# A change to a kernel

A Trainium2 kernel in raw Bass. Each change is traced through the code before it is run; then its result is given, and at the end why.

## The inputs

The reference program's inputs, by name, type and shape:

~~~text
x: float32 [64, 256, 256]
ctx_768: float32 [64, 120, 192]
L0_xattn_Wq: float32 [256, 256]
L0_xattn_Wk: float32 [192, 256]
L0_xattn_Wv: float32 [192, 256]
L0_xattn_Wo: float32 [256, 256]
L0_xattn_bo: float32 [256]
L0_ffn_ln1_g: float32 [256]
L0_ffn_ln1_b: float32 [256]
L0_ffn_w1: float32 [1024, 256]
L0_ffn_b1: float32 [1024]
L0_ffn_ln2_g: float32 [1024]
L0_ffn_ln2_b: float32 [1024]
L0_ffn_w2: float32 [256, 1024]
L0_ffn_b2: float32 [256]
~~~

## The kernel

This version passes the check below. Parts that the changes do not touch are left out, as marked.

~~~python
from contextlib import ExitStack
import numpy as np
import concourse.bass as bass
from concourse import mybir
P = 128
ALU = mybir.AluOpType
ACT = mybir.ActivationFunctionType
AX = mybir.AxisListType
F32 = mybir.dt.float32
F16 = mybir.dt.float16
BF16 = mybir.dt.bfloat16
HEADS = 8
# ... lines 13 to 15 left out
MAGIC = 12582912.0
# ... lines 17 to 19 left out
def live(b, n):
    return not isinstance(b, int) or 0 <= b < n
def after(eng, sem, count):
    if not (isinstance(count, int) and count <= 0):
        eng.wait_ge(sem, count)
def steps(eng, first, last, skew_first, skew_last, body, unroll=2, aside={}):
    skew_last -= (skew_last - skew_first) % unroll
    for i in range(first, skew_first):
        body(i, i % unroll)
        if i in aside:
            aside[i]()
    with eng.Fori(skew_first, skew_last - unroll + 1, unroll) as i:
        for n in range(unroll):
            body(i + n, n)
    for i in range(skew_last, last):
        body(i, i % unroll)
        if i in aside:
            aside[i]()
def xattn_ffn(nc, x, x_t, ctx_t_in, wq, wk, wv, wo, bo, ln1_g, ln1_b, w1, b1, ln2_g, ln2_b, w2, b2, out):
    NB, ROWS, D = x.shape
    KV = ctx_t_in.shape[3]
    F = w1.shape[2]
    T = ROWS // P
    C = D // P
    FC = F // P
# ... lines 45 to 48 left out
    NBIAS = 6
    r_rows = nc.dram_tensor("r_rows", [NB, ROWS], F32, kind="Internal").ap()
    with ExitStack() as ctx:
        def sb(name, shape, dt=F32, scope=ctx):
            return scope.enter_context(nc.sbuf_tensor(name, shape, dt))
        def sem(name):
            return ctx.enter_context(nc.semaphore(name))
# ... lines 56 to 75 left out
        w1_t = sb("w1_t", [P, C, F], BF16)
        w2_t = sb("w2_t", [P, FC, D], BF16)
        w_mean = sb("w_mean", [P, 2])
        bias_mov = sb("bias_mov", [NBIAS, F], BF16)
# ... lines 80 to 86 left out
        h_dq = sb("h_dq", [P, NB, T])
        bias_row = sb("bias_row", [P, NB, T, NBIAS], BF16)
        wq_load = sem("wq_load")
        s_load = sem("s_load")
# ... lines 91 to 96 stand in the diff
        s_id = sem("s_id")
        s_map = sem("s_map")
        s_head = sem("s_head")
        wq_sum = sem("wq_sum")
        wq_centred = sem("wq_centred")
# ... lines 102 to 107 stand in the diff
        xt_loaded = [sem(f"xt_loaded{p}") for p in range(2)]
# ... lines 109 to 115 stand in the diff
        r_chain = sem("r_chain")
        r_done = sem("r_done")
# ... lines 118 to 148 left out
        hq_done = sem("hq_done")
# ... lines 150 to 166 left out
        x_r = sb("x_r", [P, 2, T])
# ... lines 168 to 194 left out
        h_inv = sb("h_inv", [P, NB, T])
        h_res = sb("h_res", [P, NB, T])
        h_res2 = sb("h_res2", [P, NB, T])
        table = sb("table", [P, 1])
# ... lines 199 to 204 stand in the diff
        u_ps = sem("u_ps")
        gelu_done = sem("gelu_done")
# ... lines 207 to 228 left out
        w1_raw = sb("w1_raw", [P, C, F], scope=early_mem)
        w2_raw = sb("w2_raw", [P, FC, D], scope=early_mem)
        b1_row = sb("b1_row", [1, F], scope=early_mem)
        b1_part = sb("b1_part", [1, 3, F], BF16, scope=early_mem)
        wq_sb = sb("wq_sb", [P, C, D], scope=early_mem)
        w_abs = sb("w_abs", [P, 2, 2], scope=early_mem)
        w_inv = sb("w_inv", [P, 2], scope=early_mem)
        early_mem.close()
        ffn_mem = ctx.enter_context(ExitStack())
        g2_bc = sb("g2_bc", [P, F], scope=ffn_mem)
        b2n_bc = sb("b2n_bc", [P, F], scope=ffn_mem)
        h_t = sb("h_t", [P, 2, T, C, P], BF16, scope=ffn_mem)
        bias_st = sb("bias_st", [NBIAS, 2, T, P], BF16, scope=ffn_mem)
        g = sb("g", [P, 2, T, F], scope=ffn_mem)
        gn = sb("gn", [P, 2, T, F], scope=ffn_mem)
# ... lines 244 to 253 left out
        g_dev = sb("g_dev", [P, T, F], BF16, scope=ffn_mem)
# ... lines 255 to 260 left out
        biast_p = bank[3][0:NBIAS, 512 - 2 * P:512].rearrange("p (t n) -> p t n", t=T)
        u_p = [pair_a.rearrange("p a n -> p (a n)"), pair_b.rearrange("p a n -> p (a n)")]
# ... lines 263 to 269 stand in the diff
        with nc.Block() as block:
            @block.sync
            def _(sp):
                def load_rows():
# ... lines 274 to 280 stand in the diff
                    raw, src = ((w1_raw, w1), (w2_raw, w2))[n // 4]
                    sp.dma_start(raw[:, :, :].rearrange("p a n -> p (a n)")[:, part],
# ... lines 283 to 289 stand in the diff
                    sp.dma_start(wo_sb[:, :, :], wo.rearrange("(c p) n -> p c n", p=P)).then_inc(s_load, 16)
                    sp.dma_start(bo_bc[:, :], bo.rearrange("(a n) -> a n", a=1).to_broadcast([P, D])).then_inc(s_load, 16)
                def load_gains():
                    sp.wait_ge(x_ssq, NB * T)
# ... lines 294 to 300 stand in the diff
                    b = i + 3
                    if live(b, NB):
                        after(sp, q_done, b - 1)
                        sp.dma_start(ctx_t[:, q, :, :], ctx_t_in[b]).then_inc(ctx_loaded[q], 16)
                        after(sp, h_centred, b - 5)
                        sp.dma_start(xt[:, q, :, :], x_t[b]).then_inc(xt_loaded[q], 16)
                    b = i + 5
# ... lines 308 to 317 stand in the diff
                            sp.wait_ge(h_centred, b - 3)
                        after(sp, x1_stored[r], (b - r) * 4)
                        sp.dma_start(xr[:, r, :, :], x[b].rearrange("(t p) n -> p t n", p=P)).then_inc(xr_loaded[r], 16)
                    b, r = i - 2, (n + 2) % 4
                    if live(b, NB):
                        sp.wait_ge(x1_done, b + 1)
# ... lines 324 to 330 stand in the diff
                    sp.wait_ge(x1_stored[r], NB * 4)
                sp.wait_ge(bias_load, 16 * NBIAS)
            @block.gpsimd
            def _(pool):
# ... lines 335 to 339 left out
                for m, value in ((neg_half, -0.5), (eps_t, LN_EPS), (inv_d3, 1.0 / D ** 3), (inv_f3, 1.0 / F ** 3)):
# ... lines 341 to 352 left out
                                       fill=SUM_SCALE, base=-n, pattern=[[-SR, C * T], [-32, HC], [0, 32]],
                                       channel_multiplier=1).then_inc(s_map, 1)
# ... lines 355 to 374 stand in the diff
                    pool.tensor_copy(h_dq[:, b, :], h_cl[:, q, :])
                    for t in range(T):
                        last = pool.tensor_scalar(h[:, r, t, :], h[:, r, t, :], h_qs[:, q, t:t + 1], MAGIC,
                                                  ALU.mult, ALU.add)
                    last.then_inc(hq_done, 1)
                def attn(i, n):
                    p, q = n % 2, 1 - n % 2
                    b = i + 3
                    if live(b, NB):
                        pool.wait_ge(x_ssq, b * T + T)
                        pool.tensor_tensor(x_var[:, q, :], x_dev[:, q, :], inv_d3[:, :], ALU.mult).then_inc(r_chain, 1)
# ... lines 386 to 392 stand in the diff
                        pool.wait_ge(xr_loaded[r], (b - r) * 4 + 16)
                        pool.tensor_tensor(xr[:, r, :, :], xr[:, r, :, :], bo_bc[:, :].unsqueeze(1).to_broadcast([P, T, D]),
                                           ALU.add).then_inc(xr_done, 1)
# ... lines 396 to 403 left out
                def ffn(j, n):
                    p, q = n % 2, 1 - n % 2
                    r3 = (n + 3) % 4
                    b = j - 1
                    if live(b, NB):
                        pool.wait_ge(gqs_done, b + 1)
                        if live(j, NB):
                            pool.wait_ge(g_affine, j * T + T)
                        after(pool, out_done, (b - 3) * T)
                        pool.tensor_tensor(g_dq[:, r3, :], g_cl[:, q, :], w_mean[:, 1:2].to_broadcast([P, T]),
                                           ALU.mult).then_inc(gdq_done, 1)
                        for t in range(T):
                            pool.tensor_scalar(gn[:, q, t, :], gn[:, q, t, :], g_qs[:, q, t:t + 1], MAGIC_H,
                                               ALU.mult, ALU.add).then_inc(gq_done, 1)
                    b = j + 1
                    if live(b, NB):
                        pool.wait_ge(ssq_done, b * T + T)
                        pool.tensor_tensor(g_var[:, q, :], g_ssq[:, q, :], inv_f3[:, 0:1].to_broadcast([P, T]),
                                           ALU.mult).then_inc(gr_chain, 1)
                        pool.wait_ge(gr_chain, b * 2 + 1)
                        pool.tensor_tensor(g_ve[:, q, :], g_var[:, q, :], eps_t[:, :], ALU.add).then_inc(gr_chain, 1)
                        after(pool, g_affine, j * T)
                        pool.wait_ge(gr_chain, b * 2 + 2)
                        pool.tensor_tensor(g_r[:, q, :], g_ve[:, q, :], neg_half[:, 0:T], ALU.pow).then_inc(gr_done, 1)
                    b, r = j - 3, (n + 1) % 4
                    if live(b, NB):
                        pool.wait_ge(out_done, b * T + T)
                        pool.dma_start(out[b].rearrange("(t p) n -> p t n", p=P), res[:, r, :, :],
                                       accum_op=ALU.add).then_inc(stored[r], 16)
# ... lines 433 to 436 left out
                steps(pool, A0, NB, L0, L1, attn, 4, aside)
                ffn(-1, 3)
                power(NB - 2, 2)
                ffn(0, 0)
                quantise(NB - 3, 1)
                ffn(1, 1)
                power(NB - 1, 3)
# ... lines 444 to 449 stand in the diff
                steps(pool, FFN_L0, FFN_END, FFN_L0, FFN_L1, ffn, 4)
                for r in range(4):
                    pool.wait_ge(stored[r], NB * 4)
            @block.vector
            def _(dve):
# ... lines 455 to 463 left out
                for c in range(C):
                    dve.scalar_tensor_tensor(out=wq_c[:, c, :], in0=bank[1][:, 0:D], scalar=-1.0 / D, in1=wq_sb[:, c, :],
                                             op0=ALU.mult, op1=ALU.add).then_inc(wq_centred, 1)
                dve.wait_ge(s_map, 5)
                dve.tensor_reduce(head_row[:, :], head_map[:, :, :], AX.X, ALU.add).then_inc(s_head, 1)
                dve.tensor_reduce(part_sign[:, :], part_sel[:, :], AX.X, ALU.add).then_inc(s_head, 1)
                dve.wait_ge(s_head, 2)
                dve.tensor_copy(head_sel[:, :, :], head_row[:, :].unsqueeze(2).to_broadcast([P, T * C, KV])).then_inc(s_head, 1)
                def rows_here():
# ... lines 473 to 479 stand in the diff
                def mean_magnitude():
                    dve.wait_ge(mag_sum, 1)
# ... lines 482 to 516 stand in the diff
                    b = i - 2
                    if live(b, NB):
                        dve.wait_ge(xr_done, b + 1)
                        dve.wait_ge(y_ps, b + 1)
                        dve.tensor_tensor(xr[:, r2, :, :], y_p, xr[:, r2, :, :], ALU.add).then_inc(x1_done, 1)
# ... lines 522 to 527 left out
                    if live(b, NB):
                        after(dve, split_done, b - 1)
                        dve.wait_ge(sum_ps, b + 1)
                        dve.reciprocal(inv_sum[:, q, :], sum_p).then_inc(inv_done, 1)
# ... lines 532 to 538 left out
                    if live(b, NB):
                        after(dve, spread_ps, b - 1)
                        dve.wait_ge(hi_done, b + 1)
                        dve.scalar_tensor_tensor(out=inv_part[:, q, :], in0=inv_hi[:, q, :], scalar=part_sign[:, 0:1],
                                                 in1=inv_sum[:, q, :], op0=ALU.mult, op1=ALU.add).then_inc(split_done, 1)
                    b = i - 3
                    if live(b, NB):
# ... lines 546 to 549 left out
                        for t in range(T):
                            last = dve.scalar_tensor_tensor(out=h[:, r1, t, :], in0=h[:, r1, t, :],
                                                            scalar=f_r[:, q, t:t + 1], in1=b1n_bc[:, :],
                                                            op0=ALU.mult, op1=ALU.add)
# ... lines 554 to 562 left out
                    if live(b, NB):
# ... lines 564 to 566 left out
                        dve.tensor_tensor(o_t[:, q, :, :], spread_p, o_raw[:, q, :, :], ALU.mult).then_inc(on_done, 1)
                    b = i - 2
                    if live(b, NB):
                        dve.wait_ge(x1_aggr, b + 1)
                        dve.tensor_scalar(f_ve[:, p, :], f_mv[:, p, :, 1], 1.0 + LN_EPS, LN_EPS * LN_EPS,
                                          ALU.mult, ALU.add).then_inc(f_ve_done, 1)
# ... lines 573 to 578 left out
                    if live(b, NB):
                        after(dve, hq_cast, b - 3)
                        for t in range(T):
                            last = dve.scalar_tensor_tensor(out=h[:, r2, t, :], in0=xr[:, r2, t, :],
                                                            scalar=f_mv[:, p, t, 0:1], in1=g1_bc[:, :],
                                                            op0=ALU.subtract, op1=ALU.mult)
                            if t == 0 and live(i - 3, NB):
                                after(dve, hq_done, i - 4)
                                dve.wait_ge(h_maxed, i - 2)
                                dve.tensor_scalar(h_cl[:, q, :], h_max[:, q, :], CLIP, 1.0 / QMAX,
                                                  ALU.max, ALU.mult).then_inc(h_clipped, 1)
                        last.then_inc(h_centred, 1)
                    b = i - 3
                    if live(b, NB):
                        if not live(i - 2, NB):
                            dve.wait_ge(h_maxed, b + 1)
                            dve.tensor_scalar(h_cl[:, q, :], h_max[:, q, :], CLIP, 1.0 / QMAX,
                                              ALU.max, ALU.mult).then_inc(h_clipped, 1)
                        dve.wait_ge(h_clipped, b + 1)
                        dve.reciprocal(h_qs[:, q, :], h_cl[:, q, :]).then_inc(h_scaled, 1)
                    b = i + 2
                    if live(b, NB):
# ... lines 601 to 603 left out
                        dve.tensor_tensor(q_t[:, p, :, :].rearrange("p m (t n) -> p m t n", t=T),
                                          q_p.rearrange("p m (t n) -> p m t n", t=T),
                                          r_bc[:, p, :].rearrange("p (n t) -> p t n", t=T).unsqueeze(1).to_broadcast([P, C, T, P]),
                                          ALU.mult).then_inc(q_done, 1)
                def centre(j, p):
                    dve.wait_ge(gnm_done, j + 1)
                    after(dve, gt_ps, (j - 1) * T)
                    for t in range(T):
                        dve.scalar_tensor_tensor(out=gn[:, p, t, :], in0=g[:, p, t, :], scalar=g_nm[:, p, t:t + 1],
                                                 in1=g2_bc[:, :], op0=ALU.add, op1=ALU.mult).then_inc(g_centred, 1)
                def ffn(j, n, centred=False):
                    p, q = n % 2, 1 - n % 2
                    r2 = (n + 2) % 4
                    def residual(b, t):
                        dve.wait_ge(y2_ps, b * T + T)
                        dve.wait_ge(gdq_done, b + 1)
                        if t == 0:
                            after(dve, stored[r2], (b - r2) * 4)
                        dve.scalar_tensor_tensor(out=res[:, r2, t, :], in0=y2_p[:, t, :], scalar=g_dq[:, r2, t:t + 1],
                                                 in1=b2_bc[:, :], op0=ALU.mult, op1=ALU.add).then_inc(out_done, 1)
                    if live(j, NB) and not centred:
                        centre(j, p)
                    if live(j, NB):
                        dve.wait_ge(gr_done, j + 1)
                        for t in range(T):
                            dve.wait_ge(g_centred, j * T + t + 1)
                            dve.scalar_tensor_tensor(out=gn[:, p, t, :], in0=gn[:, p, t, :], scalar=g_r[:, p, t:t + 1],
                                                     in1=b2n_bc[:, :], op0=ALU.mult, op1=ALU.add).then_inc(g_affine, 1)
                        dve.wait_ge(g_affine, j * T + T)
                        dve.tensor_reduce(g_max[:, p, :], gn[:, p, :, :], AX.X, ALU.max,
                                          apply_absolute_value=True).then_inc(g_maxed, 1)
                    if live(j - 2, NB):
                        residual(j - 2, 0)
                    if live(j, NB):
                        dve.wait_ge(g_maxed, j + 1)
                        dve.tensor_scalar(g_cl[:, p, :], g_max[:, p, :], CLIP, 1.0 / QMAX, ALU.max, ALU.mult).then_inc(g_clipped, 1)
                    if live(j - 2, NB):
                        residual(j - 2, 1)
                    if live(j, NB):
                        dve.wait_ge(g_clipped, j + 1)
                        after(dve, gq_done, (j - 1) * T)
                        dve.reciprocal(g_qs[:, p, :], g_cl[:, p, :]).then_inc(gqs_done, 1)
                def add_y(b, r):
                    dve.wait_ge(xr_done, b + 1)
                    dve.wait_ge(y_ps, b + 1)
                    dve.tensor_tensor(xr[:, r, :, :], y_p, xr[:, r, :, :], ALU.add).then_inc(x1_done, 1)
                def invert(b, r):
                    p = r % 2
                    dve.wait_ge(split_done, b - 1)
                    dve.wait_ge(sum_ps, b + 1)
                    dve.reciprocal(inv_sum[:, p, :], sum_p).then_inc(inv_done, 1)
                def split(b, r):
                    p = r % 2
                    dve.wait_ge(spread_ps, b - 1)
                    dve.wait_ge(hi_done, b + 1)
                    dve.scalar_tensor_tensor(out=inv_part[:, p, :], in0=inv_hi[:, p, :], scalar=part_sign[:, 0:1],
                                             in1=inv_sum[:, p, :], op0=ALU.mult, op1=ALU.add).then_inc(split_done, 1)
                def weigh(b, r):
                    p = r % 2
                    dve.wait_ge(y_ps, b - 1)
                    dve.wait_ge(o_done, b + 1)
                    dve.wait_ge(spread_ps, b + 1)
                    dve.tensor_tensor(o_t[:, p, :, :], spread_p, o_raw[:, p, :, :], ALU.mult).then_inc(on_done, 1)
                def statistics(b, r):
# ... lines 668 to 677 left out
                    dve.tensor_scalar(f_ve[:, p, :], f_mv[:, p, :, 1], 1.0 + LN_EPS, LN_EPS * LN_EPS,
                                      ALU.mult, ALU.add).then_inc(f_ve_done, 1)
                def centre_h(b, r):
                    p = r % 2
                    dve.wait_ge(hq_cast, b - 3)
                    for t in range(T):
                        last = dve.scalar_tensor_tensor(out=h[:, r, t, :], in0=xr[:, r, t, :],
                                                        scalar=f_mv[:, p, t, 0:1], in1=g1_bc[:, :],
                                                        op0=ALU.subtract, op1=ALU.mult)
                    last.then_inc(h_centred, 1)
                def affine_h(b, r):
# ... lines 689 to 691 left out
                    for t in range(T):
                        last = dve.scalar_tensor_tensor(out=h[:, r, t, :], in0=h[:, r, t, :],
                                                        scalar=f_r[:, p, t:t + 1], in1=b1n_bc[:, :],
                                                        op0=ALU.mult, op1=ALU.add)
# ... lines 696 to 699 left out
                    dve.wait_ge(hq_done, b - 1)
                    dve.wait_ge(h_maxed, b + 1)
                    dve.tensor_scalar(h_cl[:, p, :], h_max[:, p, :], CLIP, 1.0 / QMAX,
                                      ALU.max, ALU.mult).then_inc(h_clipped, 1)
                    dve.wait_ge(h_clipped, b + 1)
                    dve.reciprocal(h_qs[:, p, :], h_cl[:, p, :]).then_inc(h_scaled, 1)
                steps(dve, A0, NB - 1, L0, L1, attn, 4, aside)
# ... lines 707 to 710 left out
                invert(NB - 2, 2)
                split(NB - 2, 2)
                weigh(NB - 2, 2)
                dve.wait_ge(gains_loaded, 32)
# ... lines 715 to 726 stand in the diff
                statistics(NB - 1, 3)
                affine_h(NB - 2, 2)
# ... lines 729 to 735 stand in the diff
            def _(act):
                act.dma_start(wq_sb[:, :, :], wq.rearrange("(c p) n -> p c n", p=P)).then_inc(wq_load, 16)
                act.dma_start(w_kv[:, 0, :], wk[0:P, :]).then_inc(kv_load, 16)
# ... lines 739 to 744 stand in the diff
                def copy_o(b, p):
                    after(act, on_done, b - 1)
                    act.wait_ge(o_ps, b + 1)
                    act.activation(o_raw[:, p, :, :], o_p, ACT.Copy).then_inc(o_done, 1)
                def high_half(b, p):
                    after(act, split_done, b - 1)
                    act.wait_ge(inv_done, b + 1)
                    act.activation(inv_hi[:, p, :], inv_sum[:, p, :], ACT.Copy).then_inc(hi_done, 1)
# ... lines 753 to 757 left out
                def copy_minima(b, p):
                    after(act, sc_ps, b - 1)
                    act.wait_ge(nmt_ps, b + 1)
                    act.activation(nm_t[:, p, :], nmt_p, ACT.Copy).then_inc(nmt_done, 1)
                def attn(i, n):
# ... lines 763 to 767 left out
                    if live(b, NB):
                        after(act, r_chain, 2 * b - 3)
                        act.wait_ge(x_loaded[p], (b - p) * 8 + 16)
                        for t in range(T):
                            act.activation(x_sq[:, p, t, :], x_in[:, p, t, :], ACT.Copy,
                                           accum_out=x_sum[:, p, t:t + 1]).then_inc(x_summed, 1)
                        for t in range(T):
                            act.wait_ge(x_summed, b * T + t + 1)
                            act.activation(x_sq[:, p, t, :], x_in[:, p, t, :], ACT.Square, scale=-float(D),
                                           bias=x_sum[:, p, t:t + 1], accum_out=x_dev[:, p, t:t + 1]).then_inc(x_ssq, 1)
                    b = i - 1
                    if live(b, NB):
                        copy_o(b, q)
                        high_half(b, q)
# ... lines 782 to 788 left out
                    if live(b, NB):
                        act.wait_ge(kvq_ps, b + 1)
                        act.wait_ge(q_done, b + 1)
                        act.activation(k_t[:, p, :, :], k_p, ACT.Copy).then_inc(k_done, 1)
                        after(act, o_ps, b - 3)
                        act.activation(v_sb[:, r, :], v_p, ACT.Copy).then_inc(v_done, 1)
                def deviation(b, t, p):
                    act.wait_ge(gelu_done, b * T + t + 1)
                    act.activation(g_dev[:, t, :], g[:, p, t, :], ACT.Square, scale=-float(F),
                                   bias=g_sum[:, p, t:t + 1], accum_out=g_ssq[:, p, t:t + 1]).then_inc(ssq_done, 1)
                def gelu(b, t, p):
                    act.wait_ge(u_ps, b * T + t + 1)
                    act.activation(g[:, p, t, :], u_p[t], ACT.Gelu, scale=h_dq[:, b, t:t + 1],
                                   accum_out=g_sum[:, p, t:t + 1]).then_inc(gelu_done, 1)
                def deviations(b, p):
# ... lines 804 to 806 left out
                    act.activation(g_nm[:, p, :], g_sum[:, p, :], ACT.Copy, scale=-1.0 / F).then_inc(gnm_done, 1)
                    deviation(b, 1, p)
                def rows_turned(b, p):
                    act.wait_ge(ht_ps, b + 1)
                    after(act, u_ps, (b - 1) * T)
                    act.activation(h_t[:, p, :, :, :], ht_p, ACT.Copy)
                    act.activation(bias_st[:, p, :, :], biast_p, ACT.Copy).then_inc(ht_done, 1)
                def gelus_turned(b):
                    for t in range(T):
                        act.wait_ge(gt_ps, b * T + t + 1)
                        after(act, y2_ps, (b - 1) * T + t + 1)
                        act.activation(g_t_words[:, t, :], gt_words[:, t, :], ACT.Copy).then_inc(gt_done, 1)
                def ffn(j, n):
                    q = 1 - n % 2
                    b = j + 1
                    if live(b, NB):
                        after(act, g_centred, j * T)
                        for t in range(T):
                            gelu(b, t, q)
                        deviations(b, q)
                    b = j + 3
                    if live(b, NB):
                        rows_turned(b, q)
# ... lines 830 to 836 stand in the diff
                copy_minima(NB - 1, 1)
                high_half(NB - 3, 1)
# ... lines 839 to 844 left out
                high_half(NB - 2, 0)
# ... lines 846 to 849 left out
                act.activation(w2_sum[:, :], y2_p[:, 0, :], ACT.Copy).then_inc(w2_summed, 1)
                cast_rows(NB - 4, 0)
# ... lines 852 to 860 stand in the diff
                    gelu(2, t, 0)
                deviations(2, 0)
# ... lines 863 to 872 stand in the diff
                low, high = slice(0, HALF), slice(HALF, P)
                def strip(j):
                    return slice(32 * j, 32 * j + 32)
# ... lines 876 to 888 left out
                def sum_magnitudes():
                    pe.wait_ge(mag_done, 4)
                    pe.wait_ge(q_done, W_STEP + 15)
                    pe.wait_ge(k_done, W_STEP + 15)
                    for n in range(2):
                        last = pe.matmul(bank[2][:, 0:2], ones[:, :], w_abs[:, n, :], start=(n == 0), stop=(n == 1))
# ... lines 895 to 901 stand in the diff
                        last = pe.matmul(y2_p[:, 0, :], ident_b[:, :], w2_t[:, f, :], start=(f == 0), stop=(f == FC - 1))
                    last.then_inc(w2s_ps, 1)
                aside = {-1: row_maps, 0: last_loads, W_STEP + 12: sum_magnitudes}
                def rows_up(b, t, p):
                    pe.wait_ge(ht_done, b + 1)
                    after(pe, gelu_done, (b - 1) * T + t + 1)
                    for m in range(F // 512):
                        cols = slice(m * 512, (m + 1) * 512)
                        for c in range(C):
                            pe.matmul(u_p[t][:, cols], h_t[:, p, t, c, :], w1_t[:, c, cols],
                                      start=(c == 0), stop=False)
                        last = pe.matmul(u_p[t][:, cols], bias_st[:, p, t, :], bias_mov[:, cols],
                                         start=False, stop=True)
                    last.then_inc(u_ps, 1)
                def turn_rows(b):
                    after(pe, ht_done, b)
                    for t in range(T):
                        for c in range(C):
                            pe.transpose(ht_p[:, t, c, :], hq[:, b, t, c * P:(c + 1) * P], ident_b[:, :])
                        last = pe.matmul(biast_p[:, t, :], bias_row[:, b, t, :], ident_b[:, :],
                                         start=True, stop=True)
                    last.then_inc(ht_ps, 1)
                def ffn(j, n):
                    p, q = n % 2, 1 - n % 2
                    b = j + 2
                    if live(b, NB):
                        for t in range(T):
                            rows_up(b, t, p)
                    b = j + 3
                    if live(b, NB):
                        turn_rows(b)
                    b = j - 1
                    if live(b, NB):
                        if isinstance(b, int) and b == 0:
                            pe.wait_ge(x1_done, NB)
                        for t in range(T):
                            pe.wait_ge(gq_done, b * T + t + 1)
                            after(pe, gt_done, (b - 1) * T + t + 1)
                            for f in range(FC):
                                last = pe.transpose(gt_p[:, t, f, :],
                                                    gn_half[:, q, t, 2 * f * P:2 * (f + 1) * P:2], ident_h[:, :])
                            last.then_inc(gt_ps, 1)
                        after(pe, out_done, b * T)
                        if isinstance(b, int) and b == 0:
                            pe.wait_ge(w2_summed, 1)
                        for t in range(T):
                            pe.wait_ge(gt_done, b * T + t + 1)
                            for f in range(FC):
                                pe.matmul(y2_p[:, t, :], g_t[:, t, f, :], w2_t[:, f, :],
                                          start=(f == 0), stop=False)
                            pe.matmul(y2_p[:, t, :], neg_one[:, :], w2_sum[:, :],
                                      start=False, stop=True).then_inc(y2_ps, 1)
# ... lines 954 to 1010 left out
                def spread_inverses(b, p):
                    pe.wait_ge(split_done, b + 1)
                    for c in range(C):
                        for t in range(T):
                            last = pe.matmul(spread_p[:, c, t * P:(t + 1) * P],
                                             spread[:, c * T + t, :, :].rearrange("p j n -> p (j n)"),
                                             inv_part[:, p, :], start=True, stop=True)
                    last.then_inc(spread_ps, 1)
# ... lines 1019 to 1029 left out
                def project(b, p):
                    pe.wait_ge(on_done, b + 1)
                    for t in range(T):
                        for c in range(C):
                            last = pe.matmul(y_p[:, t, :], o_t[:, p, c, t * P:(t + 1) * P],
                                             wo_sb[:, c, :], start=(c == 0), stop=(c == C - 1))
                    last.then_inc(y_ps, 1)
                def attn(i, n):
# ... lines 1038 to 1047 left out
                    if live(i - 1, NB):
                        spread_inverses(i - 1, q)
# ... lines 1050 to 1053 left out
                    if live(i - 1, NB):
                        project(i - 1, q)
                steps(pe, A0, NB - 2, L0, L1, attn, 4, aside)
# ... lines 1057 to 1063 stand in the diff
                turn_minima(NB - 1, 1)
                scores(NB - 2, 0)
                spread_inverses(NB - 3, 1)
# ... lines 1067 to 1070 left out
                project(NB - 3, 1)
# ... lines 1072 to 1077 left out
                spread_inverses(NB - 2, 0)
                project(NB - 2, 0)
                values(NB - 1, 3)
                rows_up(1, 0, 1)
# ... lines 1082 to 1095 stand in the diff
       "L0_ffn_ln1_g", "L0_ffn_ln1_b", "w1_t", "L0_ffn_b1", "L0_ffn_ln2_g", "L0_ffn_ln2_b",
       "w2_t", "L0_ffn_b2"]
def laid_out(inputs):
# ... lines 1099 to 1104 left out
    for name, w in (("w1_t", a["L0_ffn_w1"]), ("w2_t", a["L0_ffn_w2"])):
        rows, cols = w.shape[1], w.shape[0]
        a[name] = w.T.reshape(rows // P, P, cols).transpose(1, 0, 2)
# ... lines 1108 to 1122 left out
~~~

## The check

Each version is built for the chip and then run in the instruction-level simulator with its race detector on. The run must end, and the outputs must be finite and agree with the reference within bounds. A version can fail by a data race, a semaphore race, a deadlock, NaN or inf, wrong values, a read of memory that it has not written, or a refusal by the build. The simulator fills memory that was never written with NaN and refuses most reads of bytes that still belong to an earlier tile.

## Change 1, to the kernel above

~~~diff
--- before.py
+++ after.py
@@ -91,6 +91,7 @@
         kv_load = sem("kv_load")
         s_sel = sem("s_sel")
         w_load = sem("w_load")
+        b1_load = sem("b1_load")
         rows_load = sem("rows_load")
         bias_load = sem("bias_load")
         s_const = sem("s_const")
@@ -102,6 +103,8 @@
         mag_done = sem("mag_done")
         mag_sum = sem("mag_sum")
         mean_done = sem("mean_done")
+        w_rounded = sem("w_rounded")
+        w_clamped = sem("w_clamped")
         tern_done = sem("tern_done")
         s_b1 = sem("s_b1")
         x_loaded = [sem(f"x_loaded{p}") for p in range(2)]
@@ -109,7 +112,7 @@
         ctx_loaded = [sem(f"ctx_loaded{p}") for p in range(2)]
         xr_loaded = [sem(f"xr_loaded{r}") for r in range(4)]
         x1_stored = [sem(f"x1_stored{r}") for r in range(4)]
-        r_stored = sem("r_stored")
+        r_stored = [sem(f"r_stored{p}") for p in range(2)]
         r_loaded = [sem(f"r_loaded{p}") for p in range(2)]
         x_summed = sem("x_summed")
         x_ssq = sem("x_ssq")
@@ -199,6 +202,8 @@
         gains_loaded = sem("gains_loaded")
         w2_summed = sem("w2_summed")
         w2s_ps = sem("w2s_ps")
+        scale_done = sem("scale_done")
+        scale_inv = sem("scale_inv")
         split_chain = sem("split_chain")
         ht_ps = sem("ht_ps")
         ht_done = sem("ht_done")
@@ -263,7 +268,7 @@
         A0, L0, L1 = -5, 24, NB - 5
         FFN_L0, FFN_L1, FFN_END = 4, NB - 3, NB + 3
         N_CONST = 6 + C * T
-        SPLIT = NB - 12
+        SPLIT = (0, (NB - 12) // 2, NB - 12, NB)
         W_STEP = 4
         def left(b):
             return min(b, NB) if isinstance(b, int) else b
@@ -274,7 +279,7 @@
                     for dst, src in ((g1_bc, ln1_g), (b1n_bc, ln1_b)):
                         sp.dma_start(dst[:, :], src.rearrange("(a n) -> a n", a=1).to_broadcast([P, D])).then_inc(rows_load, 16)
                 def load_late_rows():
-                    sp.dma_start(b1_row[:, :], b1.rearrange("(a n) -> a n", a=1)).then_inc(w_load, 16)
+                    sp.dma_start(b1_row[:, :], b1.rearrange("(a n) -> a n", a=1)).then_inc(b1_load, 16)
                     sp.dma_start(b2_bc[:, :], b2.rearrange("(a n) -> a n", a=1).to_broadcast([P, D])).then_inc(w_load, 16)
                 def load_weight(n):
                     part = slice(n % 4 * F * C // 4, (n % 4 + 1) * F * C // 4)
@@ -283,7 +288,6 @@
                                  src.rearrange("p a n -> p (a n)")[:, part]).then_inc(w_load, 16)
                 def place_bias():
                     sp.wait_ge(s_b1, 4)
-                    sp.wait_ge(w_load, 16 * 10)
                     for n, part in enumerate((0, 1, 2, 0, 1, 0)):
                         sp.dma_start(bias_mov[n:n + 1, :], b1_part[0:1, part, :]).then_inc(bias_load, 16)
                 def load_last():
@@ -294,7 +298,7 @@
                     for dst, src in ((g2_bc, ln2_g), (b2n_bc, ln2_b)):
                         sp.wait_ge(kvq_ps, NB)
                         sp.dma_start(dst[:, :], src.rearrange("(a n) -> a n", a=1).to_broadcast([P, F])).then_inc(gains_loaded, 16)
-                aside = {-3: load_last, -1: load_rows, W_STEP - 1: load_late_rows, W_STEP + 17: place_bias, NB - 1: load_gains}
+                aside = {-3: load_last, 0: load_rows, W_STEP - 1: load_late_rows, W_STEP + 9: place_bias, NB - 1: load_gains}
                 aside.update({W_STEP + n: (lambda n=n: load_weight(n)) for n in range(8)})
                 def attn(i, n):
                     p, q = n % 2, 1 - n % 2
@@ -308,10 +312,12 @@
                     if live(b, NB):
                         after(sp, x_ssq, (b - 1) * T)
                         sp.dma_start(x_in[:, q, :, :], x[b].rearrange("(t p) n -> p t n", p=P)).then_inc(x_loaded[q], 16)
-                    b = i + 3
-                    if live(b, NB):
+                    for b in ((0, 1) if isinstance(i, int) and i == -3 else () if isinstance(i, int) and i < -1 else (i + 3,)):
+                        if not live(b, NB):
+                            continue
                         sp.wait_ge(r_done, b + 1)
-                        sp.dma_start(r_rows[b].rearrange("(p t) -> p t", t=T), x_r[:, q, :]).then_inc(r_stored, 16)
+                        q = b % 2 if isinstance(b, int) else 1 - n % 2
+                        sp.dma_start(r_rows[b].rearrange("(p t) -> p t", t=T), x_r[:, q, :]).then_inc(r_stored[q], 16)
                     b, r = i + 1, (n + 1) % 4
                     if live(b, NB):
                         if not live(i + 3, NB):
@@ -324,7 +330,8 @@
                         sp.dma_start(out[b].rearrange("(t p) n -> p t n", p=P), xr[:, r, :, :]).then_inc(x1_stored[r], 16)
                     b = i + 3
                     if live(b, NB):
-                        sp.wait_ge(r_stored, b * 16 + 16)
+                        q = 1 - n % 2
+                        sp.wait_ge(r_stored[q], (b - q) * 8 + 16)
                         sp.dma_start(r_bc[:, q, :], r_rows[b].rearrange("(a n) -> a n", a=1).to_broadcast([P, ROWS])).then_inc(r_loaded[q], 16)
                 steps(sp, A0, NB + 2, L0, L1, attn, 4, aside)
                 for r in range(4):
@@ -355,20 +362,26 @@
                 pool.wait_ge(s_const, N_CONST)
                 def bias_here():
                     pool.wait_ge(s_load, 16 * 2)
-                def ternary(m, n):
-                    raw, wt = ((w1_raw, w1_t), (w2_raw, w2_t))[m]
-                    k = 3 * m + n
-                    if n == 0:
-                        pool.wait_ge(mean_done, 2)
-                        pool.tensor_scalar(raw[:, :, :], raw[:, :, :], w_inv[:, m:m + 1], MAGIC, ALU.mult, ALU.add).then_inc(tern_done, 1)
-                    elif n == 1:
-                        pool.wait_ge(tern_done, k)
-                        pool.tensor_scalar(raw[:, :, :], raw[:, :, :], MAGIC, 1.0, ALU.subtract, ALU.min).then_inc(tern_done, 1)
-                    else:
-                        pool.wait_ge(tern_done, k)
-                        pool.tensor_scalar(wt[:, :, :], raw[:, :, :], -1.0, None, ALU.max).then_inc(tern_done, 1)
-                aside = {-1: bias_here}
-                aside.update({W_STEP + 13 + n: (lambda n=n: ternary(n // 3, n % 3)) for n in range(6)})
+                def round_weight(m):
+                    raw = (w1_raw, w2_raw)[m]
+                    pool.wait_ge(mean_done, 2)
+                    pool.tensor_scalar(raw[:, :, :], raw[:, :, :], w_inv[:, m:m + 1], MAGIC, ALU.mult, ALU.add).then_inc(w_rounded, 1)
+                def split_scales(m):
+                    v = slice(SPLIT[m], SPLIT[m + 1])
+                    n = SPLIT[m + 1] - SPLIT[m]
+                    k = 5 * m
+                    pool.wait_ge(scale_inv, m + 1)
+                    pool.tensor_copy(bias_row[:, v, :, 0:3], h_inv[:, v, :].unsqueeze(3).to_broadcast([P, n, T, 3])).then_inc(split_chain, 1)
+                    pool.wait_ge(split_chain, k + 1)
+                    pool.tensor_tensor(h_res[:, v, :], h_inv[:, v, :], bias_row[:, v, :, 0], ALU.subtract).then_inc(split_chain, 1)
+                    pool.wait_ge(split_chain, k + 2)
+                    pool.tensor_copy(bias_row[:, v, :, 3:5], h_res[:, v, :].unsqueeze(3).to_broadcast([P, n, T, 2])).then_inc(split_chain, 1)
+                    pool.wait_ge(split_chain, k + 3)
+                    pool.tensor_tensor(h_res2[:, v, :], h_res[:, v, :], bias_row[:, v, :, 3], ALU.subtract).then_inc(split_chain, 1)
+                    pool.wait_ge(split_chain, k + 4)
+                    pool.tensor_copy(bias_row[:, v, :, 5], h_res2[:, v, :]).then_inc(split_chain, 1)
+                aside = {-1: bias_here, NB - 6: lambda: split_scales(0), NB - 5: lambda: split_scales(1)}
+                aside.update({W_STEP + 13 + n: (lambda n=n: round_weight(n)) for n in range(2)})
                 def quantise(b, r):
                     q = r % 2
                     pool.wait_ge(h_scaled, b + 1)
@@ -386,7 +399,7 @@
                         pool.wait_ge(r_chain, b * 2 + 1)
                         pool.tensor_tensor(x_ve[:, q, :], x_var[:, q, :], eps_t[:, :], ALU.add).then_inc(r_chain, 1)
                         pool.wait_ge(r_chain, b * 2 + 2)
-                        after(pool, r_stored, (b - 1) * 16)
+                        after(pool, r_stored[q], (b - q) * 8)
                         pool.tensor_tensor(x_r[:, q, :], x_ve[:, q, :], neg_half[:, 0:T], ALU.pow).then_inc(r_done, 1)
                     b, r = i, n % 4
                     if live(b, NB):
@@ -444,6 +457,7 @@
                 quantise(NB - 2, 2)
                 ffn(2, 2)
                 quantise(NB - 1, 3)
+                split_scales(2)
                 ffn(3, 3)
                 for r in range(4):
                     pool.wait_ge(x1_stored[r], NB * 4)
@@ -473,7 +487,7 @@
                     dve.wait_ge(rows_load, 16 * 2)
                 def magnitude(n):
                     m, part = n // 2, n % 2
-                    dve.wait_ge(w_load, 16 * 10)
+                    dve.wait_ge(w_load, 16 * 9)
                     w = (w1_raw, w2_raw)[m][:, :, :].rearrange("p a n -> p (a n)")
                     dve.tensor_reduce(w_abs[:, part, m:m + 1], w[:, part * C * F // 2:(part + 1) * C * F // 2], AX.X, ALU.add,
                                       apply_absolute_value=True).then_inc(mag_done, 1)
@@ -482,35 +496,31 @@
                     dve.tensor_scalar(w_mean[:, :], bank[2][:, 0:2], 1.0 / (F * D), CLIP, ALU.mult, ALU.max).then_inc(mean_done, 1)
                     dve.wait_ge(mean_done, 1)
                     dve.reciprocal(w_inv[:, :], w_mean[:, :]).then_inc(mean_done, 1)
+                def clamp_weight(n):
+                    m, part = n // 2, n % 2
+                    raw = (w1_raw, w2_raw)[m][:, :, :].rearrange("p a n -> p (a n)")[:, part * C * F // 2:(part + 1) * C * F // 2]
+                    dve.wait_ge(w_rounded, m + 1)
+                    dve.tensor_scalar(raw, raw, MAGIC - 1.0, MAGIC + 1.0, ALU.max, ALU.min).then_inc(w_clamped, 1)
                 def split_bias(n):
                     if n % 2 == 0:
                         after(dve, s_b1, n)
+                        dve.wait_ge(b1_load, 16)
                         dve.tensor_copy(b1_part[:, n // 2, :], b1_row[:, :]).then_inc(s_b1, 1)
                     else:
                         dve.wait_ge(s_b1, n)
                         dst = b1_row[:, :] if n == 1 else b1_part[:, 2, :]
                         dve.tensor_tensor(dst, b1_row[:, :], b1_part[:, n // 2, :], ALU.subtract).then_inc(s_b1, 1)
-                def split_scales(first, last, k):
-                    v = slice(first, last)
-                    n = last - first
-                    dve.wait_ge(hq_done, last)
-                    dve.tensor_scalar(h_dq[:, v, :], h_dq[:, v, :], w_mean[:, 0:1], None, ALU.mult).then_inc(split_chain, 1)
-                    dve.wait_ge(split_chain, k + 1)
-                    dve.reciprocal(h_inv[:, v, :], h_dq[:, v, :]).then_inc(split_chain, 1)
-                    dve.wait_ge(split_chain, k + 2)
-                    dve.tensor_copy(bias_row[:, v, :, 0:3], h_inv[:, v, :].unsqueeze(3).to_broadcast([P, n, T, 3])).then_inc(split_chain, 1)
-                    dve.wait_ge(split_chain, k + 3)
-                    dve.tensor_tensor(h_res[:, v, :], h_inv[:, v, :], bias_row[:, v, :, 0], ALU.subtract).then_inc(split_chain, 1)
-                    dve.wait_ge(split_chain, k + 4)
-                    dve.tensor_copy(bias_row[:, v, :, 3:5], h_res[:, v, :].unsqueeze(3).to_broadcast([P, n, T, 2])).then_inc(split_chain, 1)
-                    dve.wait_ge(split_chain, k + 5)
-                    dve.tensor_tensor(h_res2[:, v, :], h_res[:, v, :], bias_row[:, v, :, 3], ALU.subtract).then_inc(split_chain, 1)
-                    dve.wait_ge(split_chain, k + 6)
-                    dve.tensor_copy(bias_row[:, v, :, 5], h_res2[:, v, :]).then_inc(split_chain, 1)
-                aside = {-1: rows_here, W_STEP + 12: mean_magnitude,
-                         NB - 7: lambda: split_scales(0, SPLIT // 2, 0), NB - 6: lambda: split_scales(SPLIT // 2, SPLIT, 7)}
+                def invert_scales(n):
+                    v = slice(SPLIT[n], SPLIT[n + 1])
+                    dve.wait_ge(hq_done, SPLIT[n + 1])
+                    dve.tensor_scalar(h_dq[:, v, :], h_dq[:, v, :], w_mean[:, 0:1], None, ALU.mult).then_inc(scale_done, 1)
+                    dve.wait_ge(scale_done, n + 1)
+                    dve.reciprocal(h_inv[:, v, :], h_dq[:, v, :]).then_inc(scale_inv, 1)
+                aside = {1: rows_here, W_STEP + 12: mean_magnitude,
+                         NB - 7: lambda: invert_scales(0), NB - 6: lambda: invert_scales(1)}
                 aside.update({W_STEP + 8 + n: (lambda n=n: magnitude(n)) for n in range(4)})
-                aside.update({W_STEP + 13 + n: (lambda n=n: split_bias(n)) for n in range(4)})
+                aside.update({W_STEP + 14 + n: (lambda n=n: clamp_weight(n)) for n in range(4)})
+                aside.update({W_STEP + 4 + n: (lambda n=n: split_bias(n)) for n in range(4)})
                 def attn(i, n):
                     p, q = n % 2, 1 - n % 2
                     r1, r2 = (n + 1) % 4, (n + 2) % 4
@@ -715,12 +725,12 @@
                 centre(0, 0)
                 add_y(NB - 2, 2)
                 ffn(0, 0, True)
+                invert(NB - 1, 3)
                 statistics(NB - 2, 2)
+                split(NB - 1, 3)
                 affine_h(NB - 3, 1)
+                weigh(NB - 1, 3)
                 centre_h(NB - 2, 2)
-                invert(NB - 1, 3)
-                split(NB - 1, 3)
-                weigh(NB - 1, 3)
                 centre(1, 1)
                 add_y(NB - 1, 3)
                 ffn(1, 1, True)
@@ -729,7 +739,7 @@
                 centre_h(NB - 1, 3)
                 ffn(2, 2)
                 affine_h(NB - 1, 3)
-                split_scales(SPLIT, NB, 14)
+                invert_scales(2)
                 ffn(3, 3)
                 steps(dve, FFN_L0, FFN_END, FFN_L0, FFN_L1, ffn, 4)
             @block.scalar
@@ -739,6 +749,14 @@
                 act.dma_start(w_kv[:, 1, :], wv[0:P, :]).then_inc(kv_load, 16)
                 act.dma_start(w_kv[0:HALF, 2, :], wk[P:P + HALF, :]).then_inc(kv_load, 16)
                 act.dma_start(w_kv[HALF:P, 2, :], wv[P:P + HALF, :]).then_inc(kv_load, 16)
+                def place_weight(n):
+                    m, part = n // 2, n % 2
+                    raw, wt = ((w1_raw, w1_t), (w2_raw, w2_t))[m]
+                    cols = slice(part * C * F // 2, (part + 1) * C * F // 2)
+                    act.wait_ge(w_clamped, n + 1)
+                    act.activation(wt[:, :, :].rearrange("p a n -> p (a n)")[:, cols],
+                                   raw[:, :, :].rearrange("p a n -> p (a n)")[:, cols], ACT.Copy, bias=-MAGIC).then_inc(tern_done, 1)
+                aside = {W_STEP + 15 + n: (lambda n=n: place_weight(n)) for n in range(4)}
                 def cast_rows(b, r):
                     act.wait_ge(hq_done, b + 1)
                     act.activation(hq[:, b, :, :], h[:, r, :, :], ACT.Copy, bias=-MAGIC).then_inc(hq_cast, 1)
@@ -830,7 +848,7 @@
                     b = j - 1
                     if live(b, NB):
                         gelus_turned(b)
-                steps(act, A0, NB - 2, L0, L1, attn, 4)
+                steps(act, A0, NB - 2, L0, L1, attn, 4, aside)
                 cast_rows(NB - 6, 2)
                 copy_o(NB - 3, 1)
                 rows_turned(0, 0)
@@ -852,9 +870,9 @@
                 copy_o(NB - 1, 1)
                 for t in range(T):
                     gelu(1, t, 1)
+                high_half(NB - 1, 1)
                 deviations(1, 1)
                 rows_turned(2, 0)
-                high_half(NB - 1, 1)
                 cast_rows(NB - 3, 1)
                 act.wait_ge(g_centred, T)
                 for t in range(T):
@@ -863,10 +881,10 @@
                 rows_turned(3, 1)
                 rows_turned(4, 0)
                 gelus_turned(0)
+                ffn(2, 2)
                 cast_rows(NB - 2, 2)
-                ffn(2, 2)
+                ffn(3, 3)
                 cast_rows(NB - 1, 3)
-                ffn(3, 3)
                 steps(act, FFN_L0, FFN_END, FFN_L0, FFN_L1, ffn, 4)
             @block.tensor
             def _(pe):
@@ -895,7 +913,7 @@
                     last.then_inc(mag_sum, 1)
                     pe.wait_ge(mean_done, 1)
                 def sum_weights():
-                    pe.wait_ge(tern_done, 6)
+                    pe.wait_ge(tern_done, 4)
                     pe.wait_ge(q_done, NB)
                     pe.wait_ge(k_done, NB)
                     for f in range(FC):
@@ -1057,7 +1075,7 @@
                 maxima(NB - 1, 1)
                 values(NB - 3, 1)
                 sums(NB - 3, 1)
-                pe.wait_ge(split_chain, 14)
+                pe.wait_ge(split_chain, 10)
                 pe.wait_ge(v_done, NB)
                 pe.wait_ge(q_done, NB)
                 turn_rows(0)
@@ -1082,14 +1100,14 @@
                 sums(NB - 1, 1)
                 rows_up(1, 1, 1)
                 turn_rows(2)
+                spread_inverses(NB - 1, 1)
+                project(NB - 1, 1)
                 for t in range(T):
                     rows_up(2, t, 0)
-                spread_inverses(NB - 1, 1)
-                project(NB - 1, 1)
                 turn_rows(3)
                 ffn(1, 1)
                 ffn(2, 2)
-                pe.wait_ge(split_chain, 21)
+                pe.wait_ge(split_chain, 15)
                 ffn(3, 3)
                 steps(pe, FFN_L0, FFN_END, FFN_L0, FFN_L1, ffn, 4)
 INS = ["x", "x_t", "ctx_t", "L0_xattn_Wq", "L0_xattn_Wk", "L0_xattn_Wv", "L0_xattn_Wo", "L0_xattn_bo",
~~~

### Trace

1. Hunks in order.
 - New semaphores `b1_load`, `w_rounded`, `w_clamped`, `scale_done`, `scale_inv`; `r_stored` becomes two, by parity.
 - `SPLIT` becomes a tuple of four bounds.
 - sync: `b1_row` on `b1_load`; `place_bias` loses its `w_load` wait and moves to step 13; `load_rows` moves to 0; `r_rows` stores for b=0 and 1 both go out at i=-3.
 - gpsimd: six ternary passes become two `round_weight`; it gains `split_scales`.
 - vector: `magnitude` waits 16*9; new `clamp_weight`; `split_bias` at 8 to 11; `invert_scales`; tail order changed.
 - scalar: `place_weight` at 19 to 22; `high_half(NB - 1, 1)` earlier; two `cast_rows` later.
 - tensor: thresholds 4, 10 and 15; `spread_inverses(NB - 1, 1)` and `project(NB - 1, 1)` go before `rows_up(2, ...)`.

2. `r_stored` counts. Store b=0 adds 16 to [0], b=1 adds 16 to [1], b=2 (i=-1) takes [0] to 32. The r_bc load at i=-3 has n=1, q=0 and waits (0-0)*8+16=16; at i=-2, q=1, b=1 it waits 16; at i=-1, b=2 it waits 32. In the loop i=24: n=0, q=1, b=27, (27-1)*8+16=224, which is 14 odd stores (1..27). gpsimd at b=2 waits 16 on [0] before rewriting `x_r[:, 0]`; at b=3 it waits 16 on [1]. One parity never has two stores in flight, since the sync queue waits for each before the next of that parity. i=-2 yields `()`, so b=1 is not stored twice.

3. Can the early store of b=1 hang? At i=-3 the sync engine waits `r_done` 2, so gpsimd must finish its i=-2 body. That needs `x_ssq` 4. The x_in loads of b=0 and 1 are issued at i=-5 and -4, and b=2 precedes the stores in the i=-3 body. The scalar statistics header is left out; slot `p`, against the sync engine's `q` for b=i+5 and gpsimd's b=i+3, fits b=i+4, so b=1 is summed at i=-3, before any k copy. gpsimd's `bias_here` comes only after -1. No return edge appears. `q` is reset before the r_bc load, so the stray q=1 at i=-3 is harmless.

4. `r_bc` reuse: in the same body `after(sp, q_done, b - 1)` precedes, covering block b-2's read of that slot.

5. Weight loads. `w_load` now collects b2_bc plus eight parts: 9 DMAs, 144. `magnitude` waits exactly that total, so no partial count is used. `b1_row` has its own 16, waited at `split_bias(0)` in step 8, loaded at sync step 3. The chain is s_b1 0→1→2→3→4, each step waited; `place_bias` at 13 waits 4. Removing its `w_load` wait exposes nothing: it reads only `b1_part`, whose writers s_b1 counts.

6. `rows_here` at 1: is g1_bc read earlier? `centre_h` work uses b=i-2, first live at i=2, after the aside of step 1. b1n_bc is first read at i=3. The loads come after sync body 0, which depends on q_done 2 and r_done 4, both reached without vector step 2.

7. Ternary path. gpsimd rounds at 17 and 18 after `mean_done` 2 (vector aside 16). Clamps at vector steps 18 to 21 wait `w_rounded` 1,1,2,2. Placement at scalar 19 to 22 waits `w_clamped` 1..4 with matching halves of the flattened tile. All these keys are below 24, where asides run, and no vector key collides (1, 8-11, 12-15, 16, 18-21, NB-7, NB-6). MAGIC±1 is exact in fp32, so clamp then `bias=-MAGIC` gives -1, 0 or 1, exact in bf16. The Trainium skill's ScalarE page allows an immediate bias in `func(scale * in + bias)`. `tern_done` reaches 4, as `sum_weights` waits.

8. Raw weights share space with `ffn_mem`. Is `load_gains`'s DMA into g2_bc ordered behind `place_weight`'s reads? It waits `x_ssq` NB*T, incremented by scalar instructions well behind step 22; the skill's PSUM page calls the ScalarE queue strict FIFO. Those placements waited on the clamps, which waited on gpsimd's rounding and its read of `w_inv`. Hence the last users of the raw weights are ordered before the DMA.

9. Scale splitting. `invert_scales(0)` at vector NB-7 waits `hq_done` (NB-12)//2; gpsimd `split_scales(0)` at NB-6 waits `scale_inv` 1; part 1 follows one step later on each. Neither vector body waits for gpsimd's later step. `split_chain` grows 5 per call: 5, 10, 15, matching tensor waits 10 and 15. Each intermediate wait is k+1..k+4. Operands are SBUF and elementwise, legal for GpSimd; bias_row has P plus three free dims. Its h_inv read follows `scale_inv`. The updated `h_dq` reaches the Gelu through scale_done, scale_inv, split_chain, tensor and u_ps.

10. Last split: could gpsimd block vector? Vector runs ffn(2), `affine_h(NB - 1, 3)`, `invert_scales(2)`; gpsimd runs ffn(2), `quantise(NB - 1, 3)`, `split_scales(2)`. Vector ffn(2) needs `gr_done` 3 from gpsimd ffn(1). gpsimd ffn(2) needs ssq_done 8 from scalar ffn(2), whose gelu(3) needs rows_up(3) in tensor ffn(1). Then hq_done NB, scale_inv 3, split_chain 15, tensor ffn(3). Scalar ffn(2) needs only tensor ffn(2). No cycle.

11. Moved casts: `cast_rows(NB - 1, 3)` now follows scalar ffn(3). `turn_rows(NB-1)` waits ht_done NB-1, from rows_turned(NB-2) in scalar ffn(NB-5), inside the later loop and so behind the cast. `centre_h(NB - 1, 3)` waits hq_cast NB-4, satisfied by cast NB-5.

12. Moved tail inversion. Vector `invert(NB - 1, 3)` needs sum_ps NB, which tensor posts before turn_rows(2). `split` needs `high_half`, behind gelu(1,t), which needs rows_up(1,1), already before the spread on the tensor queue. `weigh` needs spread_ps NB, and that needs only split and turn_rows(2), whose ht_done 2 is earlier. gpsimd `power(NB - 2, 2)` waits on `statistics(NB - 2, 2)`, which nothing in `invert` needs first.

13. PSUM: formerly `rows_turned(2, 0)` preceded `high_half(NB - 1, 1)`, so split_done also ordered that read of ht_p and biast_p before the spread; now it does not. Do spread_p and ht_p share a bank? Their definitions are left out. `turn_rows(0)` is preceded by waits on v_done and q_done, which points to the kvq banks, while spread waits only on split_done. No sharing is shown, but it is not excluded.

14. Against u_p: in the old order, rows_up(2) ran immediately before spread and project with no wait for gelu(2). Had they shared u_p's whole banks, gelu(2) could have read overwritten sums. Distinct banks follow, so swapping them is safe. `project` waits on_done NB, closing the spread_p read.

15. Weighing: no printed line yields a fault. The riskiest new access is the spread beside the scalar read of ht_p, closed only by inference from the v_done/q_done gate. Next is `place_weight` on aliased raw memory. The forecast is a pass.

Verdict before the run: it passes the check (chance of passing: 80 in 100).

### Result

The version passed the check.

## Why change 1 passed

A near version failed with a semaphore race:

~~~text
SemaphoreRace: SP (I-63) waits for semaphore $135 r_stored >= 16, which can be met by SP (I-59) (incremented it to 16) and also by SP (I-61) (incremented it to 32): on hardware the wait may pass after either.
~~~

From that version to this one:

~~~diff
--- before.py
+++ after.py
@@ -113,5 +113,5 @@
         xr_loaded = [sem(f"xr_loaded{r}") for r in range(4)]
         x1_stored = [sem(f"x1_stored{r}") for r in range(4)]
-        r_stored = sem("r_stored")
+        r_stored = [sem(f"r_stored{p}") for p in range(2)]
         r_loaded = [sem(f"r_loaded{p}") for p in range(2)]
         x_summed = sem("x_summed")
@@ -318,5 +318,5 @@
                         sp.wait_ge(r_done, b + 1)
                         q = b % 2 if isinstance(b, int) else 1 - n % 2
-                        sp.dma_start(r_rows[b].rearrange("(p t) -> p t", t=T), x_r[:, q, :]).then_inc(r_stored, 16)
+                        sp.dma_start(r_rows[b].rearrange("(p t) -> p t", t=T), x_r[:, q, :]).then_inc(r_stored[q], 16)
                     b, r = i + 1, (n + 1) % 4
                     if live(b, NB):
@@ -331,5 +331,6 @@
                     b = i + 3
                     if live(b, NB):
-                        sp.wait_ge(r_stored, b * 16 + 16)
+                        q = 1 - n % 2
+                        sp.wait_ge(r_stored[q], (b - q) * 8 + 16)
                         sp.dma_start(r_bc[:, q, :], r_rows[b].rearrange("(a n) -> a n", a=1).to_broadcast([P, ROWS])).then_inc(r_loaded[q], 16)
                 steps(sp, A0, NB + 2, L0, L1, attn, 4, aside)
@@ -399,5 +400,5 @@
                         pool.tensor_tensor(x_ve[:, q, :], x_var[:, q, :], eps_t[:, :], ALU.add).then_inc(r_chain, 1)
                         pool.wait_ge(r_chain, b * 2 + 2)
-                        after(pool, r_stored, (b - 1) * 16)
+                        after(pool, r_stored[q], (b - q) * 8)
                         pool.tensor_tensor(x_r[:, q, :], x_ve[:, q, :], neg_half[:, 0:T], ALU.pow).then_inc(r_done, 1)
                     b, r = i, n % 4
~~~

The weakest place is the sync engine's prologue. At i=-3 the loop `for b in ((0, 1) if isinstance(i, int) and i == -3 ...` issues the `r_rows` stores of blocks 0 and 1 with no wait on a store between them.

The near version put both on one `r_stored` and waited `b * 16 + 16`, which is 16 for block 0. The message names that wait and the two increments, to 16 and to 32, either of which may meet it.

Here `.then_inc(r_stored[q], 16)` with `q = b % 2` separates them. The wait `sp.wait_ge(r_stored[q], (b - q) * 8 + 16)` asks 16 of [0] for block 0, 16 of [1] for block 1 and 32 of [0] for block 2. Each store is waited before the next of its parity is issued, so only one store can meet each wait. On gpsimd, `(b - q) * 8` counts the same way before `x_r` is rewritten.

The kernel before the change was safe with one semaphore, because each body waited for its store before the next was issued.

The rule comes from the message; the Trainium skill's DMA page agrees: an intermediate count does not tell which bytes landed, so the page advises one semaphore per in-flight slot. On a chip the near version could likely load `r_bc` before block 0's row has landed; not run.

The trace in hindsight. The forecast was right. Step 2 decided it: its counts 16, 16, 32 and 224 recount correctly, and it saw that "One parity never has two stores in flight". Step 15 nevertheless named the spread beside the `ht_p` read as riskiest.

Step 10 has false words: "Scalar ffn(2) needs only tensor ffn(2)". It also waits `after(act, g_centred, j * T)`, which is 4, met by vector's `centre(1, 1)` before `invert_scales(2)`; the absence of a cycle stands.

Step 3's b=i+4 for the statistics, step 12's `power` wait and the bank layout in steps 13 and 14 rested on left-out lines. The result settles the bank doubts for the simulator only.

To carry over. When a change issues two DMAs before the first is waited for, check each wait on their shared semaphore for a second increment that could meet it; with one semaphore per parity, recount every threshold per parity on each engine that waits.
